# A change to a kernel

A Trainium2 kernel in raw Bass. Each change is traced through the code before it is run; then its result is given, and at the end why.

## The inputs

From the reference program:

~~~python
kernel_name = 'mk_early_fusion_d1_tok_img768_r4_755968'
~~~

The reference program's inputs, by name, type and shape:

~~~text
x: float32 [32, 64, 64, 3]
txt: float32 [32, 32, 192]
L0_tok_W: float32 [768, 192]
L0_tok_b: float32 [192]
L0_tok_pos_emb: float32 [16, 192]
L0_attn_Wq: float32 [192, 192]
L0_attn_bq: float32 [192]
L0_attn_Wk: float32 [192, 192]
L0_attn_bk: float32 [192]
L0_attn_Wv: float32 [192, 192]
L0_attn_bv: float32 [192]
L0_attn_Wo: float32 [192, 192]
L0_attn_bo: float32 [192]
L0_ffn_gate_w: float32 [8, 192]
L0_ffn_w13: float32 [8, 1024, 192]
L0_ffn_w2: float32 [8, 192, 512]
L0_ffn_norm_w: float32 [8, 192]
~~~

## The kernel

This version passes the check below. Parts that the changes do not touch are left out, as marked.

~~~python
from contextlib import ExitStack
import numpy as np
import concourse.bass as bass
from concourse import mybir
F32 = mybir.dt.float32
F32R = mybir.dt.float32r
BF16 = mybir.dt.bfloat16
U32 = mybir.dt.uint32
ALU = mybir.AluOpType
ACT = mybir.ActivationFunctionType
AX = mybir.AxisListType
P = 128
B, IMG, PATCH, CH = 32, 64, 16, 3
NPATCH = (IMG // PATCH) ** 2
PDIM = PATCH * PATCH * CH
PK = PDIM // P
NTXT = 32
S = NPATCH + NTXT
D = 192
D0, D1 = P, D - P
HEADS, HD = 12, 16
N = B * S
HALF = 64
WIDE = HALF + S
GROUPS = 4
GT = 3
GP = 4
NT = GROUPS * GT
NPAIR = GROUPS * GP
GTOK = GT * P
E, H = 8, 512
MH = H // P
CAP = -(-5 * 2 * N // (4 * E))
CC, CR = 4, CAP // 4
ROW = D + E + 2
W_COL, ID_COL, RMS_COL = D, D + E, D + E + 1
SPP = E * CAP // P
FAR = 1.0e5
LN_EPS, RMS_EPS = 1e-5, 1e-6
assert CAP == 480 and N == 1536 and GTOK == 2 * S * GP
ORDER = [0, 2, 1, 3, 8, 10, 4, 6, 5, 7, 9, 11]
VCOLS = np.concatenate([np.arange(h * HD, (h + 1) * HD) for h in ORDER])
SCATTERED = {5: (0,), 6: (1,), 7: (2,), 9: (3,), 10: (4,), 11: (5,), 13: (6, 7), 14: (8,)}
LATE = (9, 10, 11)
BATCHES = [(0, 1, 2), (3, 4, 5), (6, 7, 8), (9,), (10, 11)]
# ... lines 46 to 48 left out
SMALL = SPARE0 + SPP
def shape_constants():
# ... lines 51 to 59 left out
        at = (np.arange(P) + i * P) % S
# ... lines 61 to 67 left out
    experts = np.tile(np.arange(E, dtype=np.float32), (P, 1))
# ... lines 69 to 72 left out
    c["number"] = np.tile(np.arange(CAP, dtype=np.float32), (P, 1))
# ... lines 74 to 76 left out
def front(j):
    i, g = j % GP, j // GP
    first = GT * g
    xt = {0: first + 2, 2: first + 3, 3: first + 4}.get(i)
    qk = xt
    qkt = {0: first + 1, 1: first + 2, 3: first + 3}.get(i)
    keep = lambda t: t if t is not None and 0 <= t < NT else None
    return keep(xt), keep(qk), keep(qkt)
def projected(j):
    i, g = j % GP, j // GP
    t = {2: GT * g, 3: GT * g + 1, 0: GT * g - 1}.get(i)
    return t if t is not None and 0 <= t < NT else None
def last_tile(j):
    return GT * (j // GP) + min(j % GP, GT - 1)
def pairs_for(t):
    return GP * (t // GT) + t % GT + 2
def build(nc, patches, hinit, posb, tokb, tokw, wqkg, wv, wo, wot, gate, w13, w2, normw,
          rope, mask, small, order, number, ident, out):
    slots = nc.dram_tensor("slots", (E * CAP, ROW), F32, kind="Internal").ap()
    with ExitStack() as ctx:
        def sb(name, shape, dt=F32):
            return ctx.enter_context(nc.sbuf_tensor(name, shape, dt))
        def sem(name):
            return ctx.enter_context(nc.semaphore(name))
        idle_sb = sb("idle_sb", [P, 512], BF16)
        ident_sb = sb("ident_sb", [P, P])
        rope_sb = sb("rope_sb", [P, GT, 2, D])
        mask_sb = sb("mask_sb", [P, S])
        maskb_sb = sb("maskb_sb", [P, S], BF16)
        identb_sb = sb("identb_sb", [P, P], BF16)
        small_sb = sb("small_sb", [P, SMALL])
        orderf_sb = sb("orderf_sb", [P, P])
        before_sb = sb("before_sb", [P, P], BF16)
        every_sb = sb("every_sb", [P, P], BF16)
        place_sb = sb("place_sb", [P, GTOK])
        mean_sb = sb("mean_sb", [P, P])
        tokw_all = sb("tokw_all", [P, PK * D])
        tokw_sb = tokw_all[:, :].rearrange("p (k d) -> p k d", k=PK)
        first_rows = tokw_all[0:CR, 0:CC * ROW].rearrange("p (c r) -> p c r", c=CC)
        number_sb = sb("number_sb", [P, CAP])
        slotf = sb("slotf", [P, 2 * len(LATE)])
        lowest = sb("lowest", [P, len(LATE)])
        posb_sb = sb("posb_sb", [P, D])
        tokb_sb = sb("tokb_sb", [P, D])
        ptok_sb = sb("ptok_sb", [P, GROUPS, D])
        wqkg0_sb = sb("wqkg0_sb", [P, 2 * D + E])
        wqkg1_sb = sb("wqkg1_sb", [D1 + 1, 2 * D + E])
        wv0_sb = sb("wv0_sb", [P, D])
        wv1_sb = sb("wv1_sb", [D1 + 1, D])
        wo0_sb = sb("wo0_sb", [P, D + E])
# ... lines 127 to 153 left out
        xT0 = sb("xT0", [P, 2, GTOK])
        xT1 = sb("xT1", [D1 + 1, 2, GTOK])
        parts_sb = sb("parts_sb", [P, len(LATE) * 2 * P])
        rc = parts_sb[:, 0:2 * D]
        rs = parts_sb[:, 2 * D:4 * D]
        zx = parts_sb[:, :].rearrange("p (q d) -> p q d", q=len(LATE))
        qp = sb("qp", [P, 416])
        kk = sb("kk", [P, 2 * P])
        qT_sb = sb("qT_sb", [P, 2 * 3 * GTOK])
        qT = qT_sb[:, :].rearrange("p (a n k) -> p a n k", a=2, n=3)
        place1 = qT_sb[:, 0:len(LATE) * CAP].rearrange("p (q c) -> p q c", q=len(LATE))
        vbd = sb("vbd", [P, 2, 2, HEADS // 2, 2, HD + 1])
        sm = sb("sm", [P, HEADS * S])
        mx = sb("mx", [P, HEADS])
        pr = sb("pr", [P, 2, HEADS, HALF])
        pT = sb("pT", [P, 2, HEADS // 2, WIDE])
        rden = sb("rden", [P, HEADS])
        att = sb("att", [P, 2, D])
        oT0 = sb("oT0", [P, 2, GTOK])
        oT1 = sb("oT1", [D1 + 1, 2, GTOK])
        st2 = sb("st2", [P, 6])
        mv2 = sb("mv2", [P, 2, 2])
        vp = sb("vp", [P, 2, 2])
        pw = sb("pw", [P, NT, 2])
        rows = sb("rows", [P, NT, ROW])
        gx = sb("gx", [P, NT, E])
        lg = sb("lg", [P, NT, E])
        top = sb("top", [P, NT, E])
        choice = sb("choice", [P, NT, E], U32)
        chosen = sb("chosen", [P, GT, 2])
        hot = sb("hot", [P, GT, 2, E])
        hots = sb("hots", [P, GT, E], BF16)
        count = sb("count", [P, E])
        pos = sb("pos", [P, GT, E])
        posk = sb("posk", [P, GT, 2, E])
        pk = sb("pk", [P, GT * 2])
        base = sb("base", [P, GT * 2])
        over = sb("over", [P, GT * 2])
        gapd = sb("gapd", [P, GT])
        ratio = sb("ratio", [P, GT])
        total = sb("total", [P, GT])
        wts = sb("wts", [P, GT, 2])
        wk = sb("wk", [P, GT, 2, E])
        slot = sb("slot", [P, NT * 2], U32)
        wah = sb("wah", [P, 2, 2 * H], F32R)
        wal = sb("wal", [P, 2, 2 * H], F32R)
        wbh = sb("wbh", [P, 2, 2 * H], F32R)
        wbl = sb("wbl", [P, 2, 2 * H], F32R)
        w2_sb = sb("w2_sb", [P, 2, MH, D])
        nw0_sb = sb("nw0_sb", [P, E])
        nw1_sb = sb("nw1_sb", [P, E])
        z0h = sb("z0h", [P, 2, CAP], F32R)
        z0l = sb("z0l", [P, 2, CAP], F32R)
        z1 = sb("z1", [P, 2, CAP], F32R)
        tok = sb("tok", [CR, E, CC], U32)
        sc = [ctx.enter_context(nc.psum_tensor(f"scores{i}", [P, 2, 512], F32)) for i in range(2)]
        b4 = ctx.enter_context(nc.psum_tensor("bank4", [P, 512], F32))
        b5 = ctx.enter_context(nc.psum_tensor("bank5", [P, 512], F32))
        b6 = ctx.enter_context(nc.psum_tensor("bank6", [P, 512], F32))
        b7 = ctx.enter_context(nc.psum_tensor("bank7", [P, 512], F32))
        up_bank = [sc[0][:, 0, :], sc[0][:, 1, :], sc[1][:, 0, :], sc[1][:, 1, :]]
        s_idle = sem("idle_operand_ready")
        s_patch = sem("patches_in"); s_patch_rest = sem("other_patches_in")
        s_tokw = sem("tokw_in"); s_posb = sem("posb_in"); s_tokb = sem("tokb_in"); s_posum = sem("pos_bias_sum")
        s_h0 = sem("first_text_in"); s_h = sem("other_text_in")
        s_ident = sem("ident_in"); s_small = sem("small_in")
        s_wqkg = [sem("wqkg0_in"), sem("wqkg1_in")]
        s_rope = [sem(f"rope_phase{i}_in") for i in range(GT)]
        s_mask = sem("mask_in"); s_order = sem("order_in")
        s_wv = [sem("wv0_in"), sem("wv1_in")]
        s_wo = [sem("wo0_in"), sem("wo1_in")]
        s_wot = [sem("wot0_in"), sem("wot1_in")]
        s_gatew = [sem("gate0_in"), sem("gate1_in")]
# ... lines 227 to 236 left out
        s_xn = sem("xn_ready"); s_xt = sem("xn_turned"); s_xT = sem("xT_ready")
        s_qkp = sem("qk_product"); s_std = sem("std1_ready"); s_rot = sem("rope_parts")
        s_k = sem("k_ready"); s_q = sem("q_ready")
        s_kt = sem("k_turned"); s_qt = sem("q_turned"); s_kbd = sem("keys_ready"); s_qT = sem("qT_ready")
        s_vp = sem("v_product"); s_v = sem("v_ready")
        s_sc = sem("scores"); s_mx = sem("maximum_ready"); s_sh = sem("scores_shifted"); s_exp = sem("exp_ready")
        s_pt = sem("probs_turned"); s_pT = sem("pT_ready")
        s_pv = sem("values_product"); s_den = sem("denominator"); s_att = sem("attention_ready")
        s_ot = sem("attention_turned"); s_oT = sem("oT_ready"); s_proj = sem("projection")
        s_res = sem("residual_added"); s_lg = sem("logits_ready"); sC = sem("vector_step_C"); s_st2 = sem("statistics2"); s_diff = sem("logit_difference"); s_asg = sem("assign_step")
        s_vp2 = sem("variance2_ready"); s_pw = sem("rstd2_rms_ready"); s_row = sem("row_ready")
        s_top = sem("logits_sorted"); s_choice = sem("choice_ready")
        sR = sem("vector_step_R"); s_hots = sem("hots_ready"); s_pos = sem("positions"); s_posr = sem("positions_read")
        s_gap = sem("logit_gap"); s_ratio = sem("ratio_ready"); s_slot = sem("slot_ready")
        s_disp = sem("slots_written")
        s_raw = [sem("w13_in_even"), sem("w13_in_odd")]; s_w2 = [sem("w2_in_even"), sem("w2_in_odd")]
        s_nw = [sem(f"norm_w{i}_in") for i in range(3)]
        s_zs = [sem(f"rows_of_expert{e}_in") for e in range(E)]
        s_zn = sem("z_scaled"); s_zt = sem("z_turned"); s_zh = sem("z_high"); s_z = sem("z_ready")
        s_wh = sem("weights_high"); s_wl = sem("weights_rest")
        s_up = sem("up_product"); s_silu = sem("silu_ready"); s_hT = sem("hidden_ready")
        s_down = sem("down_product"); s_xw = sem("x_weighted"); s_yw = sem("y_weighted")
        s_tok = sem("token_index"); s_number = sem("numbers_in"); s_first = sem("first_rows_in")
        s_zx = sem("late_z"); s_zxd = sem("late_z_doubled"); s_low = sem("slot_in_first_expert"); s_place1 = sem("late_place"); s_add = sem("added")
        block = ctx.enter_context(nc.Block())
        def parts(e, m):
            return (slice(0, CAP // 2), slice(CAP // 2, CAP)) if (e, m) == (E - 1, MH - 1) else (slice(0, CAP),)
        def place_patches(queue, batches):
            hg = h_all[:, :, :].rearrange("p (g t) d -> p g t d", t=GT)
            for b in batches:
                at = b * S
                queue.dma_start(hg[at % P:at % P + NPATCH, 1:GROUPS, at // P, :],
                                ptok_sb[b * NPATCH:(b + 1) * NPATCH, 1:GROUPS, :]).then_inc(s_ptok_in, 16)
        @block.sync
        def _(sp):
            sp.dma_start(patch_sb[:, :, 0:P], patches[:, :, 0:P]).then_inc(s_patch, 16)
            sp.dma_start(wqkg0_sb[:, :], wqkg[0:P, :]).then_inc(s_wqkg[0], 16)
# ... lines 274 to 288 left out
            for n, lo in enumerate((0, D1)):
                sp.dma_start(nw1_sb[lo:lo + D1, :], normw[P:D, :]).then_inc(s_nw[1 + n], 16)
            sp.wait_ge(s_ptok, GROUPS)
            sp.wait_ge(s_h, 16)
# ... lines 293 to 296 left out
            def load_w13(e):
                at = s_raw[e % 2]
                sp.dma_start(rawa_sb, w13[e * D:e * D + P, :]).then_inc(at, 16)
                for lo in (0, D1):
                    sp.dma_start(rawb_sb[lo:lo + D1, :], w13[e * D + P:(e + 1) * D, :]).then_inc(at, 16)
            def load_w2(e):
                sp.dma_start(w2_sb[:, e % 2, :, :],
                             w2[e * H:(e + 1) * H, :].rearrange("(m p) d -> p m d", p=P)).then_inc(s_w2[e % 2], 16)
# ... lines 305 to 308 left out
            def residual(lo, hi):
                sp.wait_ge(s_row, 2 * hi)
                sp.dma_start(ho[:, lo:hi, :], h_all[:, lo:hi, :]).then_inc(s_h_out, 16)
            def load_rows(e):
                sp.dma_start(zs[:, e, :, :],
                             slots[e * CAP:(e + 1) * CAP, :].rearrange("(c p) r -> p c r", p=CR)).then_inc(s_zs[e], 16)
# ... lines 315 to 333 left out
        def _(pe):
            def stay_warm(n, bank):
                for _ in range(n):
                    pe.matmul(bank[:, :], idle_sb[:, 0:P], idle_sb[:, :], start=True, stop=True)
            def patch_product(g, bank):
                for k in range(PK):
                    mm = pe.matmul(bank[:, 0:D], patch_sb[:, k, g * P:(g + 1) * P], tokw_sb[:, k, :],
                                   start=(k == 0), stop=(k == PK - 1))
                mm.then_inc(s_pe_tok, 1)
            def turn_x(t, bank):
                pe.wait_ge(s_xn, t + 1)
                pe.transpose(bank[:, 0:P], xn[:, 0:D0], ident_sb[:, :])
                pe.transpose(bank[0:D1, P:2 * P], xn[:, D0:D], ident_sb[:, :]).then_inc(s_xt, 1)
            def qk_product(t):
                pe.wait_ge(s_xT, t + 1)
                if t >= 1:
                    pe.wait_ge(s_qT, t)
                g, lo = (t // GT) % 2, (t % GT) * P
                pe.matmul(b4[:, 0:2 * D + E], xT0[:, g, lo:lo + P], wqkg0_sb[:, :], start=True, stop=False)
                pe.matmul(b4[:, 0:2 * D + E], xT1[:, g, lo:lo + P], wqkg1_sb[:, :], start=False, stop=True).then_inc(s_qkp, 1)
            def turn_qk(t):
                pe.wait_ge(s_k, t + 1)
                if t >= 1:
                    pe.wait_ge(s_kbd, 4 * t)
                for n in range(2):
                    mm = pe.transpose(b7[:, n * P:(n + 1) * P], kk[:, n * P:(n + 1) * P], ident_sb[:, :])
                mm.then_inc(s_kt, 1)
                pe.wait_ge(s_q, t + 1)
                for n in range(3):
                    mm = pe.transpose(b4[:, n * P:(n + 1) * P], qp[:, n * P:(n + 1) * P], ident_sb[:, :])
                mm.then_inc(s_qt, 1)
            def v_product(j):
                pe.wait_ge(s_xT, last_tile(j) + 1)
                if j >= 1:
                    pe.wait_ge(s_v, 4 * j)
                g, lo = (j // GP) % 2, (j % GP) * 2 * S
                for x, w, first in ((xT0, wv0_sb, True), (xT1, wv1_sb, False)):
                    for two in range(2):
                        mm = pe.matmul(b5[two * HALF:two * HALF + S, 0:D], x[:, g, lo + two * S:lo + (two + 1) * S],
                                       w[:, :], start=first, stop=not first)
                mm.then_inc(s_vp, 1)
            def scores(j):
                pe.wait_ge(s_qT, last_tile(j) + 1)
# ... lines 377 to 387 left out
                for n in range(3):
                    for two in range(2):
                        for r in range(2):
                            lo, at64, cols = two * HALF, r * HALF, slice(at + two * S, at + (two + 1) * S)
                            mm = pe.matmul(bank[lo:lo + S, r, 2 * n * S:2 * (n + 1) * S], qT[at64:at64 + HALF, g, n, cols],
                                           kbd[at64:at64 + HALF, g, n // 2, :, cols], start=False, stop=(n == 2))
                mm.then_inc(s_sc, 1)
            def turn_probs(j):
                pe.wait_ge(s_exp, j + 1)
                for p in range(HEADS // 2):
                    mm = pe.transpose(sc[j % 2][:, p // 3, (p % 3) * WIDE:(p % 3 + 1) * WIDE],
                                      pr[0:WIDE, j % 2, 2 * p:2 * p + 2, :].rearrange("p a b -> p (a b)"),
                                      ident_sb[0:WIDE, 0:WIDE])
                    if p % 3 == 2:
                        mm.then_inc(s_pt, 1)
            def values(j, b6=b6):
                pe.wait_ge(s_pT, 2 * (j + 1))
# ... lines 405 to 413 left out
                for p in range(HEADS // 2):
                    for two in range(2):
                        lo = two * HALF
                        hi = min(lo + HALF, WIDE)
                        mm = pe.matmul(b6[lo:hi, p * w:(p + 1) * w], pT[:, j % 2, p, lo:hi],
                                       vbd[:, j % 2, two, p, :, :].rearrange("p a b -> p (a b)"), start=True, stop=True)
                mm.then_inc(s_pv, 1)
            def turn_attention(j, b6=b6):
                pe.wait_ge(s_att, j + 1)
                pe.transpose(b6[:, 0:WIDE], att[0:WIDE, j % 2, 0:D0], ident_sb[0:WIDE, 0:WIDE])
                pe.transpose(b6[0:D1, P:P + WIDE], att[0:WIDE, j % 2, D0:D], ident_sb[0:WIDE, 0:WIDE]).then_inc(s_ot, 1)
            def project(t, b6=b6):
                pe.wait_ge(s_oT, pairs_for(t))
                g, lo = (t // GT) % 2, (t % GT) * P
                pe.matmul(b6[:, 0:D + E], oT0[:, g, lo:lo + P], wo0_sb[:, :], start=True, stop=False)
                pe.matmul(b6[:, 0:D + E], oT1[:, g, lo:lo + P], wo1_sb[:, :], start=False, stop=True).then_inc(s_proj, 1)
            def positions(b, bank):
                pe.wait_ge(s_hots, b + 1)
                if b == 0:
                    pe.wait_ge(s_before, 1)
                n = len(BATCHES[b])
                for i in range(n):
                    for q in range(i):
                        pe.matmul(bank[:, i * E:(i + 1) * E], every_sb[:, :], hots[:, q, :], start=(q == 0), stop=False)
                    pe.matmul(bank[:, i * E:(i + 1) * E], before_sb[:, :], hots[:, i, :], start=(i == 0), stop=True)
                for q in range(n):
                    mm = pe.matmul(bank[:, n * E:(n + 1) * E], every_sb[:, :], hots[:, q, :], start=(q == 0), stop=(q == n - 1))
                mm.then_inc(s_pos, 1)
            def turn_first():
                for bank in (b4, b5):
                    pe.matmul(bank[:, 0:CAP], idle_sb[:, 0:P], idle_sb[:, 0:CAP], start=True, stop=False)
                pe.wait_ge(s_zn, 1)
                for n, bank in enumerate((b4, b5)):
                    for c in range(CC):
                        pe.matmul(bank[:, c * CR:(c + 1) * CR], zn[:, c, n * P:(n + 1) * P],
                                  ident_sb[0:CR, 0:CR], start=False, stop=False)
            def place_late():
                last = len(LATE) - 1
                for q in range(last + 1):
                    pe.wait_ge(s_place1, q + 1)
                    pe.wait_ge(s_zxd, q + 1)
                    for n, bank in enumerate((b4, b5)):
                        mm = pe.matmul(bank[:, 0:CAP], zx[:, q, n * P:(n + 1) * P], place1[:, q, :],
                                       start=False, stop=(q == last))
                        if q == last:
                            mm.then_inc(s_zt, 1)
            pe.wait_ge(s_idle, 1)
            stay_warm(10, b6)
# ... lines 462 to 466 left out
            for t in range(GT):
                pe.matmul(sc[t // 2][:, t % 2, 0:D], place_sb[:, t * P:(t + 1) * P], ptok_sb[:, 0, :],
                          start=True, stop=True).then_inc(s_placed, 1)
            stay_warm(5, b6)
            turn_x(0, b7)
# ... lines 472 to 481 left out
            def centre_gate():
                for n in range(2):
                    pe.wait_ge(s_gatew[n], 16)
                pe.matmul(sc[1][:, 0, 0:E], mean_sb[:, :], gate_sb[:, 0, :], start=True, stop=False)
                pe.matmul(sc[1][:, 0, 0:E], mean_sb[0:D1, :], gate_sb[0:D1, 1, :], start=False, stop=True).then_inc(s_gmean, 1)
            def gate_behind_output():
                for n in range(2):
                    pe.wait_ge(s_wot[n], 16)
                for n, (w, cols) in enumerate(((P, slice(0, P)), (D1 + 1, slice(P, D + 1)))):
                    o = b6[0:w, n * E:(n + 1) * E]
                    pe.matmul(o, wot0_sb[:, cols], gatec_sb[:, 0, :], start=True, stop=False)
                    mm = pe.matmul(o, wot1_sb[:, cols], gatec_sb[0:D1, 1, :], start=False, stop=True)
                mm.then_inc(s_wog, 1)
            pe.wait_ge(s_maskb, 1)
            for j in range(NPAIR - 1):
# ... lines 497 to 572 left out
            def turn(e):
                pe.wait_ge(s_zn, e + 1)
                if e >= 1:
                    pe.wait_ge(s_z, 2 * e)
                for n, bank in enumerate((b4, b5)):
                    for c in range(CC):
                        mm = pe.transpose(bank[:, c * CR:(c + 1) * CR], zn[:, c, n * P:(n + 1) * P],
                                          ident_sb[0:CR, 0:CR])
                    mm.then_inc(s_zt, 1)
            def expert(e):
                par = e % 2
                pe.wait_ge(s_wl, 2 * (e + 1))
                pe.wait_ge(s_zh, 2 * e + 1)
                for m in range(MH):
                    q = 2 * (m % 2)
                    if e >= 1 or m >= 2:
                        pe.wait_ge(s_hT, MH * e + m - 1)
                    for r in range(2):
                        cols = slice(r * H + m * P, r * H + (m + 1) * P)
                        o = up_bank[q + r][:, 0:CAP]
                        pe.matmul(o, wah[:, par, cols], z0h[:, par, :], start=True, stop=False)
                        pe.matmul(o, wal[:, par, cols], z0h[:, par, :], start=False, stop=False)
                        if m == 0 and r == 0:
                            pe.wait_ge(s_z, 2 * e + 1)
                        pe.matmul(o, wah[:, par, cols], z0l[:, par, :], start=False, stop=False)
                        if m == 0 and r == 0:
                            pe.wait_ge(s_z, 2 * e + 2)
                        pe.matmul(o, wbh[:, par, cols], z1[:, par, :], start=False, stop=False)
                        mm = pe.matmul(o, wbl[:, par, cols], z1[:, par, :], start=False, stop=True)
                    mm.then_inc(s_up, 1)
                if 1 <= e < E - 1:
                    turn(e + 1)
                pe.wait_ge(s_w2[par], 16 * (e // 2 + 1))
                def down(c, parts, o):
                    for m in parts:
                        mm = pe.matmul(o, hT[:, m, c * CR:(c + 1) * CR], w2_sb[:, par, m, :],
                                       start=(m == 0), stop=(m == MH - 1))
                    return mm
                if e + 1 < E:
                    for c, parts in ((0, (0, 1, 2)), (2, (0, 1, 2)), (0, (3,)), (2, (3,)),
                                     (1, (0, 1, 2, 3)), (3, (0, 1, 2, 3))):
                        if parts[0] == 0 and c == 0:
                            pe.wait_ge(s_hT, MH * e + 3)
                        if parts[0] == 3 and c == 0:
                            pe.wait_ge(s_hT, MH * (e + 1))
                        if parts[0] == 0 and c % 2 == 0 and e >= 1:
                            pe.wait_ge(s_yw, CC * (e - 1) + c + 2)
# ... lines 620 to 622 left out
                        if c % 2 == 1:
                            mm.then_inc(s_down, 1)
                else:
                    banks = (b6, b7, b4, b5)
                    pe.wait_ge(s_yw, CC * e)
                    pe.wait_ge(s_z, 2 * E)
                    for c in range(CC):
                        pe.wait_ge(s_hT, MH * e + (3 if c < 2 else MH + 1))
                        for m in range(MH):
                            if c < 2 and m == MH - 1:
                                pe.wait_ge(s_hT, MH * (e + 1))
                            mm = pe.matmul(banks[c][0:CR, 0:D], hT[:, m, c * CR:(c + 1) * CR], w2_sb[:, par, m, :],
                                           start=(m == 0), stop=(m == MH - 1))
                        mm.then_inc(s_down, 1)
            pe.wait_ge(s_posr, 5)
            for e in range(E):
                expert(e)
        @block.scalar
        def _(act):
            act.dma_start(tokw_sb, tokw).then_inc(s_tokw, 16)
            act.dma_start(ident_sb[:, :], ident).then_inc(s_ident, 16)
            act.dma_start(posb_sb[:, :], posb).then_inc(s_posb, 16)
            act.dma_start(tokb_sb[:, :], tokb).then_inc(s_tokb, 16)
            act.dma_start(h_all[:, 0:GT, :], hinit[:, 0:GT, :]).then_inc(s_h0, 16)
            act.dma_start(small_sb[:, :], small).then_inc(s_small, 16)
            act.dma_start(mask_sb[:, :], mask).then_inc(s_mask, 16)
            act.dma_start(gate_sb[:, 0, :], gate[0:P, :]).then_inc(s_gatew[0], 16)
            act.dma_start(gate_sb[0:D1, 1, :], gate[P:D, :]).then_inc(s_gatew[1], 16)
            act.dma_start(orderf_sb[:, :], order).then_inc(s_order, 16)
            def copy_x(t, bank):
                g, lo = (t // GT) % 2, (t % GT) * P
                act.wait_ge(s_xt, t + 1)
                act.copy(xT0[:, g, lo:lo + P], bank[:, 0:P])
                act.copy(xT1[0:D1, g, lo:lo + P], bank[0:D1, P:2 * P]).then_inc(s_xT, 1)
            def copy_q(t):
                g, lo = (t // GT) % 2, (t % GT) * P
                act.wait_ge(s_qt, t + 1)
                act.copy(qT[:, g, :, lo:lo + P], b4[:, 0:3 * P].rearrange("p (n k) -> p n k", n=3)).then_inc(s_qT, 1)
            def copy_k(t):
                g, lo = (t // GT) % 2, (t % GT) * P
                act.wait_ge(s_kt, t + 1)
                for n in range(4):
                    act.copy(kbd[32 * n:32 * n + 32, g, :, n % 2, lo:lo + P],
                             b7[32 * n:32 * n + 32, 0:2 * P].rearrange("p (b k) -> p b k", b=2)).then_inc(s_kbd, 1)
            def copy_v(j):
                act.wait_ge(s_vp, j + 1)
                if j >= 2:
                    act.wait_ge(s_pv, j - 1)
                for two in range(2):
                    for odd in range(2):
                        row, lo = two * HALF, odd * HALF
                        act.copy(vbd[lo:lo + S, j % 2, two, :, odd, 0:HD],
                                 b5[row:row + S, 0:D].rearrange("p (a b d) -> p a b d", b=2, d=HD)[:, :, odd, :]).then_inc(s_v, 1)
            def exponent(j):
                act.wait_ge(s_sh, j + 1)
                if j >= 2:
                    act.wait_ge(s_pt, 2 * (j - 1))
                act.activation(pr[:, j % 2, :, 0:S], sm[:, :].rearrange("p (h k) -> p h k", k=S), ACT.Exp,
                               scale=HD ** -0.5).then_inc(s_exp, 1)
            def copy_probs(j):
                if j >= 2:
                    act.wait_ge(s_pv, j - 1)
                for r in range(2):
                    act.wait_ge(s_pt, 2 * j + r + 1)
                    act.copy(pT[:, j % 2, 3 * r:3 * r + 3, :].rearrange("p a b -> p (a b)"),
                             sc[j % 2][:, r, 0:3 * WIDE]).then_inc(s_pT, 1)
            def copy_attention(j, b6=b6):
                g, lo = (j // GP) % 2, (j % GP) * 2 * S
                act.wait_ge(s_ot, j + 1)
                for o, rows_, at in ((oT0, P, 0), (oT1, D1, P)):
                    ins = act.copy(o[0:rows_, g, lo:lo + 2 * S].rearrange("p (a b) -> p a b", a=2),
                                   b6[0:rows_, at:at + 2 * HALF].rearrange("p (a b) -> p a b", a=2)[:, :, 0:S])
                ins.then_inc(s_oT, 1)
            def weight(b):
                n = len(BATCHES[b])
                act.wait_ge(s_gap, b + 1)
                act.activation(ratio[:, 0:n], gapd[:, 0:n], ACT.Exp).then_inc(s_ratio, 1)
            def split_high(e, n):
                par = e % 2
                if n == 0:
                    act.wait_ge(s_raw[par], 48 * (e // 2 + 1))
                if e >= 2 and n == 0:
                    act.wait_ge(s_up, MH * (e - 1))
                act.copy((wah, wbh)[n][:, par, :], (rawa_sb, rawb_sb)[n]).then_inc(s_wh, 1)
            act.wait_ge(s_ident, 16)
            act.copy(identb_sb[:, :], ident_sb[:, :])
            act.wait_ge(s_mask, 16)
            act.copy(maskb_sb[:, :], mask_sb[:, :]).then_inc(s_maskb, 1)
            copy_x(0, b7)
            copy_x(1, b5)
# ... lines 713 to 715 left out
            for j in range(NPAIR - 1):
# ... lines 717 to 719 left out
                if j == 1:
                    for n, w in enumerate((P, D1 + 1)):
                        act.wait_ge(s_wo[n], 16)
                        act.wait_ge(s_wog, 1)
                        act.copy((wo0_sb, wo1_sb)[n][:, D:D + E], b6[0:w, n * E:(n + 1) * E]).then_inc(s_wogc, 1)
                if back:
                    copy_probs(j - 1)
                if xt is not None:
                    copy_x(xt, b7 if i == 2 else b5)
                if qkt is not None:
                    copy_q(qkt)
                exponent(j)
                if qkt is not None:
                    copy_k(qkt)
                if i in (1, 2):
                    copy_v(j)
                if i == 1 and j >= GP:
                    weight(j // GP - 1)
                if back:
                    copy_attention(j - 1)
                if i in (0, 3):
                    copy_v(j)
                if j == 0:
                    act.wait_ge(s_ptok, GROUPS)
                    act.wait_ge(s_h, 16)
                    place_patches(act, range(4, GTOK // S))
                    act.wait_ge(s_order, 16)
                    act.copy(before_sb[:, :], orderf_sb[:, :]).then_inc(s_before, 1)
                if j in (GP - 1, 2 * GP - 1):
                    split_high(0, j // GP)
            a, z = NPAIR - 2, NPAIR - 1
            exponent(z)
            copy_probs(a)
            copy_v(z)
            copy_probs(z)
            weight(3)
            copy_attention(a)
            copy_attention(z, b7)
            for q in range(len(LATE)):
                act.wait_ge(s_zx, q + 1)
                act.copy(zx[:, q, D:2 * P], zx[:, q, D0:D]).then_inc(s_zxd, 1)
            def prepare(e):
                par = e % 2
                act.wait_ge(s_zt, 2 * e + 1)
                if e >= 2:
                    act.wait_ge(s_up, MH * (e - 1))
                act.mul(z0h[:, par, :], b4[:, 0:CAP], nw0_sb[:, e:e + 1]).then_inc(s_zh, 1)
                act.wait_ge(s_zt, 2 * e + 2)
                act.mul(z1[:, par, :], b5[:, 0:CAP], nw1_sb[:, e:e + 1]).then_inc(s_zh, 1)
            def weigh_x(e):
                act.wait_ge(s_zs[e], 16)
                if e >= 1:
                    act.wait_ge(s_yw, CC * e)
                for c in range(CC):
                    ins = act.mul(xw[:, c, :], zs[:, e, c, 0:D], zs[:, e, c, W_COL + e:W_COL + e + 1])
                ins.then_inc(s_xw, 1)
            for n in range(3):
                act.wait_ge(s_nw[n], 16)
            weight(4)
            prepare(0)
            for e in range(E):
                for m in range(MH):
                    act.wait_ge(s_up, MH * e + m + 1)
                    if e >= 1 or m >= 2:
                        act.wait_ge(s_hT, MH * e + m - 1)
                    for cols in parts(e, m):
                        act.activation(sg[:, m % 2, cols], up_bank[2 * (m % 2)][:, cols], ACT.Silu).then_inc(s_silu, 1)
                    if e + 1 < E and m < 2:
                        split_high(e + 1, m)
# ... lines 789 to 795 left out
        def _(dve):
# ... lines 797 to 826 left out
            def deviation(tiles, n):
                lo, hi = tiles[0], tiles[-1] + 1
                dve.wait_ge(s_rstd1, n + 1)
                dve.tensor_tensor(std1[:, lo:hi], ve1[:, lo:hi], rstd1[:, lo:hi], ALU.mult).then_inc(s_std, 1)
            def norm1(t):
                if t >= 1:
                    dve.wait_ge(s_xt, t)
                dve.tensor_scalar(xn[:, :], h_all[:, t, :], mv[:, t:t + 1, 0], rstd1[:, t:t + 1],
                                  ALU.subtract, ALU.mult).then_inc(s_xn, 1)
            def rotate(t):
                i = t % GT
# ... lines 838 to 856 left out
            def shift(j):
                dve.wait_ge(s_sc, j + 1)
                if j >= 1:
                    dve.wait_ge(s_exp, j)
                four = sc[j % 2][:, :, 0:6 * S].rearrange("p g (h k) -> p g h k", k=S)
                dve.tensor_reduce(mx[:, :].rearrange("p (g h) -> p g h", g=2), four, AX.X, ALU.max).then_inc(s_mx, 1)
                dve.wait_ge(s_mx, j + 1)
                dve.tensor_tensor(sm[:, :].rearrange("p (g h k) -> p g h k", g=2, k=S), four,
                                  mx[:, :].rearrange("p (g h) -> p g h", g=2).unsqueeze(3).to_broadcast([P, 2, 6, S]),
                                  ALU.subtract).then_inc(s_sh, 1)
            def divide(j, b6=b6):
                dve.wait_ge(s_pv, j + 1)
                o4 = b6[0:WIDE, 0:HEADS * (HD + 1)].rearrange("p (h d) -> p h d", h=HEADS)
                dve.reciprocal(rden[0:WIDE, :], o4[:, :, HD]).then_inc(s_den, 1)
                dve.wait_ge(s_den, j + 1)
                if j >= 2:
                    dve.wait_ge(s_ot, j - 1)
                dve.tensor_tensor(att[0:WIDE, j % 2, :].rearrange("p (h d) -> p h d", h=HEADS), o4[:, :, 0:HD],
                                  rden[0:WIDE, :].unsqueeze(2).to_broadcast([WIDE, HEADS, HD]),
                                  ALU.mult).then_inc(s_att, 1)
            steps = [0]
            def link(ins):
                steps[0] += 1
                ins.then_inc(sC, 1)
                dve.wait_ge(sC, steps[0])
            def split_rest(e, n):
                par = e % 2
                dve.wait_ge(s_wh, 2 * e + n + 1)
                if n == 0:
                    dve.tensor_tensor(wal[:, par, :], rawa_sb, wah[:, par, :].bitcast(F32), ALU.subtract).then_inc(s_wl, 1)
                else:
                    dve.tensor_tensor(wbl[:, par, :], rawb_sb, wbh[:, par, :].bitcast(F32), ALU.subtract).then_inc(s_wl, 1)
            def residual(t, b6=b6):
                dve.wait_ge(s_proj, t + 1)
# ... lines 891 to 906 left out
                dve.tensor_scalar(vp[:, t % 2, 1:2], v, 1.0 + RMS_EPS / 4, LN_EPS * RMS_EPS / 4,
                                  ALU.mult, ALU.add).then_inc(s_vp2, 1)
            def late_z(t):
                q = LATE.index(t)
                dve.wait_ge(s_pw, t + 1)
                dve.tensor_scalar(zx[:, q, 0:D], h_all[:, t, :], mv2[:, t % 2, 0:1], pw[:, t, 1:2],
                                  ALU.subtract, ALU.mult).then_inc(s_zx, 1)
            def late_place(b):
                tiles = BATCHES[b]
                n, q = len(tiles), LATE.index(tiles[0])
                two = slotf[:, 2 * q:2 * (q + n)].rearrange("p (t k) -> p t k", k=2)
                link(dve.tensor_tensor(lowest[:, q:q + n], two[:, :, 0], two[:, :, 1], ALU.min))
                for i in range(n):
                    dve.tensor_scalar(place1[:, q + i, :], number_sb[:, :], lowest[:, q + i:q + i + 1], None,
                                      ALU.is_equal).then_inc(s_place1, 1)
# ... lines 922 to 953 left out
            def norm2(t):
                dve.wait_ge(s_pw, t + 1)
                dve.tensor_scalar(rows[:, t, 0:D], h_all[:, t, :], mv2[:, t % 2, 0:1], pw[:, t, 0:1],
                                  ALU.subtract, ALU.mult).then_inc(s_row, 1)
                dve.scalar_tensor_tensor(rows[:, t, RMS_COL:RMS_COL + 1], pw[:, t, 1:2], vp[:, t % 2, 0:1], pw[:, t, 0:1],
                                         ALU.mult, ALU.mult).then_inc(s_row, 1)
            def pick(b):
                tiles = BATCHES[b]
# ... lines 962 to 970 left out
                dve.tensor_tensor(hots[:, 0:n, :], hot[:, 0:n, 0, :], hot[:, 0:n, 1, :], ALU.add).then_inc(s_hots, 1)
                dve.tensor_tensor(gapd[:, 0:n], top[:, lo:hi, 1], top[:, lo:hi, 0], ALU.subtract).then_inc(s_diff, 1)
            def scale_gap(b):
                tiles = BATCHES[b]
                n, lo, hi = len(tiles), tiles[0], tiles[-1] + 1
                dve.wait_ge(s_diff, b + 1)
                dve.wait_ge(s_pw, hi)
                dve.tensor_tensor(gapd[:, 0:n], gapd[:, 0:n], pw[:, lo:hi, 0], ALU.mult).then_inc(s_gap, 1)
            def route(b):
                pick(b)
                scale_gap(b)
            def assign(b, bank):
# ... lines 983 to 991 left out
                at = 8 * b
                dve.wait_ge(s_asg, at + 1)
                dve.tensor_tensor(posk[:, 0:n, :, :], hot[:, 0:n, :, :],
                                  pos[:, 0:n, :].unsqueeze(2).to_broadcast([P, n, 2, E]), ALU.mult).then_inc(s_asg, 1)
                dve.wait_ge(s_asg, at + 2)
                dve.reciprocal(wts[:, 0:n, 0], total[:, 0:n]).then_inc(s_asg, 1)
                dve.wait_ge(s_asg, at + 3)
                dve.tensor_reduce(pk[:, 0:2 * n], posk[:, 0:n, :, :].rearrange("p a b e -> p (a b) e"), AX.X,
                                  ALU.add).then_inc(s_asg, 1)
                dve.wait_ge(s_asg, at + 4)
                dve.tensor_tensor(wts[:, 0:n, 1], wts[:, 0:n, 0], ratio[:, 0:n], ALU.mult).then_inc(s_asg, 1)
                dve.wait_ge(s_asg, at + 5)
                dve.scalar_tensor_tensor(base[:, 0:2 * n], chosen[:, 0:n, :].rearrange("p a b -> p (a b)"), float(CAP),
                                         pk[:, 0:2 * n], ALU.mult, ALU.add)
                dve.tensor_scalar(over[:, 0:2 * n], pk[:, 0:2 * n], float(CAP), FAR, ALU.is_ge, ALU.mult).then_inc(s_asg, 1)
                dve.wait_ge(s_asg, at + 6)
                dve.tensor_tensor(wk[:, 0:n, :, :], hot[:, 0:n, :, :],
                                  wts[:, 0:n, :].unsqueeze(3).to_broadcast([P, n, 2, E]), ALU.mult).then_inc(s_asg, 1)
                dve.wait_ge(s_asg, at + 7)
                dve.tensor_tensor(slot[:, 2 * lo:2 * hi], over[:, 0:2 * n], base[:, 0:2 * n], ALU.add)
                dve.wait_ge(s_asg, at + 8)
                dve.tensor_tensor(rows[:, lo:hi, W_COL:W_COL + E], wk[:, 0:n, 0, :], wk[:, 0:n, 1, :],
                                  ALU.add).then_inc(s_slot, 1)
# ... lines 1015 to 1041 left out
            def patch_tokens(g, bank):
                dve.wait_ge(s_pe_tok, g + 1)
                dve.tensor_tensor(ptok_sb[:, g, :], bank[:, 0:D], posb_sb[:, :], ALU.add).then_inc(s_ptok, 1)
# ... lines 1045 to 1061 left out
            for j in range(NPAIR - 1):
# ... lines 1063 to 1091 left out
                if j == 0:
                    dve.wait_ge(s_gmean, 1)
                    for n in range(2):
                        w = (P, D1)[n]
                        dve.tensor_tensor(gatec_sb[0:w, n, :], gate_sb[0:w, n, :], sc[1][0:w, 0, 0:E], ALU.subtract).then_inc(s_gatec, 1)
                    patch_tokens(3, sc[1][:, 1, :])
                t = projected(j)
                if t is not None:
                    residual(t)
            last_pairs()
            def scale(e):
                dve.wait_ge(s_zs[e], 16)
                if e >= 1:
                    dve.wait_ge(s_zt, 2 * e)
                dve.tensor_copy(tok[:, e, :], zs[:, e, :, ID_COL]).then_inc(s_tok, 1)
                rms = zs[:, e, :, RMS_COL:RMS_COL + 1]
                dve.tensor_tensor(zn[:, :, 0:D], zs[:, e, :, 0:D], rms.to_broadcast([CR, CC, D]), ALU.mult)
                dve.tensor_tensor(zn[:, :, D:2 * P], zs[:, e, :, D0:D], rms.to_broadcast([CR, CC, D1]),
                                  ALU.mult).then_inc(s_zn, 1)
            def z_rest(e):
                par = e % 2
                dve.wait_ge(s_zh, 2 * e + 1)
                dve.scalar_tensor_tensor(z0l[:, par, :], b4[:, 0:CAP], nw0_sb[:, e:e + 1],
                                         z0h[:, par, :].bitcast(F32), ALU.mult, ALU.subtract).then_inc(s_z, 1)
                dve.wait_ge(s_zh, 2 * e + 2)
                low = z1[D1:P, par, :]
                dve.scalar_tensor_tensor(low, b5[D1:P, 0:CAP], nw1_sb[D1:P, e:e + 1],
                                         low.bitcast(F32), ALU.mult, ALU.subtract).then_inc(s_z, 1)
            def weigh(e, c, o):
                dve.scalar_tensor_tensor(yw[:, c, :], o, zs[:, e, c, W_COL + e:W_COL + e + 1], xw[:, c, :],
                                         ALU.mult, ALU.add).then_inc(s_yw, 1)
            z_rest(0)
            for e in range(E):
                more = e + 1 < E
                for m in range(MH):
                    if e >= 1 and m == 0:
                        dve.wait_ge(s_down, 2 * e)
                    for n, cols in enumerate(parts(e, m)):
                        dve.wait_ge(s_silu, MH * e + m + n + 1)
                        dve.tensor_tensor(hT[:, m, cols], sg[:, m % 2, cols], up_bank[2 * (m % 2) + 1][:, cols],
                                          ALU.mult).then_inc(s_hT, 1)
                    if more and m == (0 if e >= 1 else MH - 1):
                        if e == 0:
                            dve.wait_ge(s_zs[0], 16)
                            dve.tensor_copy(tok[:, 0, :], zs[:, 0, :, ID_COL]).then_inc(s_tok, 1)
                        scale(e + 1)
# ... lines 1138 to 1153 left out
        def _(pool):
            pool.memset(keys[:, 0:4 * 2 * GTOK], 0.0).then_inc(s_kzero, 1)
            def rstd(tiles, n):
                lo, hi = tiles[0], tiles[-1] + 1
                pool.wait_ge(s_var1, n + 1)
                pool.tensor_tensor(rstd1[:, lo:hi], ve1[:, lo:hi], small_sb[:, POW0:POW0 + hi - lo],
                                   ALU.pow).then_inc(s_rstd1, 1)
            def rotated(t):
# ... lines 1162 to 1168 left out
                def four(x):
                    return x[:, 0:P].rearrange("p (j par d) -> p par j d", par=2, d=HD)
                def two(x):
                    return x[:, P:D].rearrange("p (j par d) -> p par j d", par=2, d=HD)
                pool.tensor_tensor(qp[:, 0:288].rearrange("p (par x) -> p par x", x=144)[:, :, 0:P].rearrange(
                    "p par (j x) -> p par j x", x=32)[:, :, :, 0:HD], four(rc), four(rs), ALU.add)
                pool.tensor_tensor(qp[:, 256:416].rearrange("p (par x) -> p par x", x=80)[:, :, 0:64].rearrange(
                    "p par (j x) -> p par j x", x=32)[:, :, :, 0:HD], two(rc), two(rs), ALU.add).then_inc(s_q, 1)
            def power2(t):
                pool.wait_ge(s_vp2, t + 1)
                pool.tensor_tensor(pw[:, t, :], vp[:, t % 2, :], small_sb[:, POW0:POW0 + 2],
                                   ALU.pow).then_inc(s_pw, 1)
            def scatter(t):
                pool.wait_ge(s_slot, [t in tiles for tiles in BATCHES].index(True) + 1)
                pool.wait_ge(s_row, 2 * (t + 1))
                for k in range(2):
                    pool.indirect_dma_start(
                        out=slots, out_offset=bass.IndirectOffsetOnAxis(ap=slot[:, 2 * t + k:2 * t + k + 1], axis=0),
                        in_=rows[:, t, :], in_offset=None,
                        bounds_check=E * CAP - 1, oob_is_err=False).then_inc(s_disp, 16)
            pool.memset(zero_sb[:, 0:SPP // 2, :], 0.0).then_inc(s_zeroed, 1)
            pool.wait_ge(s_small, 16)
# ... lines 1191 to 1220 left out
            pool.tensor_tensor(zn[:, :, D:2 * P], first_rows[:, :, D0:D], rms.to_broadcast([CR, CC, D1]),
                               ALU.mult).then_inc(s_zn, 1)
            power2(NT - 2)
            power2(NT - 1)
# ... lines 1225 to 1228 left out
            for e in range(E):
# ... lines 1230 to 1232 left out
                for c in range(CC):
                    pool.wait_ge(s_yw, CC * e + c + 1)
                    pool.indirect_dma_start(
                        out=out, out_offset=bass.IndirectOffsetOnAxis(ap=tok[:, e, c:c + 1], axis=0),
                        in_=yw[:, c, :], in_offset=None,
                        bounds_check=N + CAP - 1, oob_is_err=True, compute_op=ALU.add).then_inc(s_add, 16)
            pool.wait_ge(s_add, 64 * E)
_INS = ["patches", "hinit", "posb", "tokb", "tokw", "wqkg", "wv", "wo", "wot", "gate", "w13", "w2", "normw",
        "rope", "mask", "small", "order", "number", "ident"]
def kernel(x, txt, L0_tok_W, L0_tok_b, L0_tok_pos_emb, L0_attn_Wq, L0_attn_bq, L0_attn_Wk, L0_attn_bk,
# ... lines 1243 to 1251 left out
    arrays = {
        "patches": flat.transpose(1, 0, 2),
        "hinit": hinit.reshape(NT, P, D).transpose(1, 0, 2),
        "posb": np.tile(a["L0_tok_pos_emb"], (P // NPATCH, 1)),
        "tokb": np.tile(a["L0_tok_b"][None, :], (P, 1)),
# ... lines 1257 to 1271 left out
    for name in _INS:
        arr = np.ascontiguousarray(arrays[name])
        feeds[f"in_{name}"] = arr
        args.append(nc.dram_tensor(f"in_{name}", arr.shape, mybir.dt.from_np(arr.dtype), kind="ExternalInput").ap())
    args.append(nc.dram_tensor("out_rows", (N + CAP, D), F32, kind="ExternalOutput").ap())
# ... lines 1277 to 1280 left out
~~~

## The check

Each version is built for the chip and then run in the instruction-level simulator with its race detector on. The run must end, and the outputs must be finite and agree with the reference within bounds. A version can fail by a data race, a semaphore race, a deadlock, NaN or inf, wrong values, a read of memory that it has not written, or a refusal by the build. The simulator fills memory that was never written with NaN and refuses most reads of bytes that still belong to an earlier tile.

## Change 1, to the kernel above

~~~diff
--- before.py
+++ after.py
@@ -105,7 +105,6 @@
         maskb_sb = sb("maskb_sb", [P, S], BF16)
         identb_sb = sb("identb_sb", [P, P], BF16)
         small_sb = sb("small_sb", [P, SMALL])
-        orderf_sb = sb("orderf_sb", [P, P])
         before_sb = sb("before_sb", [P, P], BF16)
         every_sb = sb("every_sb", [P, P], BF16)
         place_sb = sb("place_sb", [P, GTOK])
@@ -169,6 +168,7 @@
         pT = sb("pT", [P, 2, HEADS // 2, WIDE])
         rden = sb("rden", [P, HEADS])
         att = sb("att", [P, 2, D])
+        orderf_sb = att[:, 0, 0:P]
         oT0 = sb("oT0", [P, 2, GTOK])
         oT1 = sb("oT1", [D1 + 1, 2, GTOK])
         st2 = sb("st2", [P, 6])
@@ -205,6 +205,7 @@
         z0h = sb("z0h", [P, 2, CAP], F32R)
         z0l = sb("z0l", [P, 2, CAP], F32R)
         z1 = sb("z1", [P, 2, CAP], F32R)
+        z1h = sb("z1h", [P, CAP], F32R)
         tok = sb("tok", [CR, E, CC], U32)
         sc = [ctx.enter_context(nc.psum_tensor(f"scores{i}", [P, 2, 512], F32)) for i in range(2)]
         b4 = ctx.enter_context(nc.psum_tensor("bank4", [P, 512], F32))
@@ -252,7 +253,7 @@
         s_raw = [sem("w13_in_even"), sem("w13_in_odd")]; s_w2 = [sem("w2_in_even"), sem("w2_in_odd")]
         s_nw = [sem(f"norm_w{i}_in") for i in range(3)]
         s_zs = [sem(f"rows_of_expert{e}_in") for e in range(E)]
-        s_zn = sem("z_scaled"); s_zt = sem("z_turned"); s_zh = sem("z_high"); s_z = sem("z_ready")
+        s_zn = sem("z_scaled"); s_zt = sem("z_turned"); s_zh = sem("z_high"); s_z1 = sem("z1_high_copied"); s_z = sem("z_ready")
         s_wh = sem("weights_high"); s_wl = sem("weights_rest")
         s_up = sem("up_product"); s_silu = sem("silu_ready"); s_hT = sem("hidden_ready")
         s_down = sem("down_product"); s_xw = sem("x_weighted"); s_yw = sem("y_weighted")
@@ -597,8 +598,11 @@
                         pe.matmul(o, wah[:, par, cols], z0l[:, par, :], start=False, stop=False)
                         if m == 0 and r == 0:
                             pe.wait_ge(s_z, 2 * e + 2)
+                            pe.wait_ge(s_z1, e + 1)
                         pe.matmul(o, wbh[:, par, cols], z1[:, par, :], start=False, stop=False)
-                        mm = pe.matmul(o, wbl[:, par, cols], z1[:, par, :], start=False, stop=True)
+                    for r in range(2):
+                        cols, at = slice(r * H + m * P, r * H + (m + 1) * P), slice(r * D1, (r + 1) * D1)
+                        mm = pe.matmul(up_bank[q + r][:, 0:CAP], wbl[at, par, cols], z1h[at, :], start=False, stop=True)
                     mm.then_inc(s_up, 1)
                 if 1 <= e < E - 1:
                     turn(e + 1)
@@ -648,7 +652,7 @@
             act.dma_start(mask_sb[:, :], mask).then_inc(s_mask, 16)
             act.dma_start(gate_sb[:, 0, :], gate[0:P, :]).then_inc(s_gatew[0], 16)
             act.dma_start(gate_sb[0:D1, 1, :], gate[P:D, :]).then_inc(s_gatew[1], 16)
-            act.dma_start(orderf_sb[:, :], order).then_inc(s_order, 16)
+            act.dma_start(orderf_sb, order).then_inc(s_order, 16)
             def copy_x(t, bank):
                 g, lo = (t // GT) % 2, (t % GT) * P
                 act.wait_ge(s_xt, t + 1)
@@ -744,7 +748,7 @@
                     act.wait_ge(s_h, 16)
                     place_patches(act, range(4, GTOK // S))
                     act.wait_ge(s_order, 16)
-                    act.copy(before_sb[:, :], orderf_sb[:, :]).then_inc(s_before, 1)
+                    act.copy(before_sb[:, :], orderf_sb).then_inc(s_before, 1)
                 if j in (GP - 1, 2 * GP - 1):
                     split_high(0, j // GP)
             a, z = NPAIR - 2, NPAIR - 1
@@ -765,7 +769,8 @@
                     act.wait_ge(s_up, MH * (e - 1))
                 act.mul(z0h[:, par, :], b4[:, 0:CAP], nw0_sb[:, e:e + 1]).then_inc(s_zh, 1)
                 act.wait_ge(s_zt, 2 * e + 2)
-                act.mul(z1[:, par, :], b5[:, 0:CAP], nw1_sb[:, e:e + 1]).then_inc(s_zh, 1)
+                act.mul(z1h[:, :], b5[:, 0:CAP], nw1_sb[:, e:e + 1]).then_inc(s_zh, 1)
+                act.copy(z1[0:D1, par, :], z1h[0:D1, :]).then_inc(s_z1, 1)
             def weigh_x(e):
                 act.wait_ge(s_zs[e], 16)
                 if e >= 1:
@@ -1114,9 +1119,8 @@
                 dve.scalar_tensor_tensor(z0l[:, par, :], b4[:, 0:CAP], nw0_sb[:, e:e + 1],
                                          z0h[:, par, :].bitcast(F32), ALU.mult, ALU.subtract).then_inc(s_z, 1)
                 dve.wait_ge(s_zh, 2 * e + 2)
-                low = z1[D1:P, par, :]
-                dve.scalar_tensor_tensor(low, b5[D1:P, 0:CAP], nw1_sb[D1:P, e:e + 1],
-                                         low.bitcast(F32), ALU.mult, ALU.subtract).then_inc(s_z, 1)
+                dve.scalar_tensor_tensor(z1[D1:P, par, :], b5[D1:P, 0:CAP], nw1_sb[D1:P, e:e + 1],
+                                         z1h[D1:P, :].bitcast(F32), ALU.mult, ALU.subtract).then_inc(s_z, 1)
             def weigh(e, c, o):
                 dve.scalar_tensor_tensor(yw[:, c, :], o, zs[:, e, c, W_COL + e:W_COL + e + 1], xw[:, c, :],
                                          ALU.mult, ALU.add).then_inc(s_yw, 1)
~~~

### Trace

1. The diff, in order.
 - `orderf_sb` loses its own tensor and becomes `att[:, 0, 0:P]`.
 - A new `z1h` [P, 480] F32R has one buffer.
 - A new semaphore `s_z1` is added.
 - In `expert`, a wait on `s_z1` is added. The `wbl` product moves to a second loop over r, reading partitions 64r to 64r+63 of `wbl` and `z1h`.
 - The order DMA and the `before_sb` copy use the new view.
 - `prepare` writes `z1h` from bank 5, then copies its lower 64 partitions to `z1` and increments `s_z1`.
 - `z_rest` reads `z1h[D1:P]` and writes `z1[D1:P, par]`.

2. Alias of `orderf_sb`. S = 16 + 32 = 48 and WIDE = 112. The first printed write of `att[.., 0, ..]` is in `divide(0)`, behind `dve.wait_ge(s_pv, 1)`. Could it land before `act.copy(before_sb[:, :], orderf_sb)` has read? `s_pv` = 1 needs `values(0)`, which waits `s_pT` >= 2. `copy_probs(0)` supplies that at j = 1, after the `j == 0` block on the ScalarE queue, and ScalarE is strict FIFO. The DMA write is awaited by `act.wait_ge(s_order, 16)` in the same block, so both hazards of the alias are ordered. `divide` writes all 112 rows that `turn_attention` reads, so no order value reaches a result. Left-out lines could hold another use of `orderf_sb`; none is printed.

3. Space. 512 B per partition are released and 1920 B added, net 1408 B. The tensors of lines 127 to 153 are left out, so the total cannot be formed.

4. Arithmetic of the split product. `load_w13` puts the same 64 rows of `w13` in both halves of `rawb_sb`, and `nw1_sb` is also loaded in both halves. `zn` columns D to 2P repeat columns D0 to D, so both halves of bank 5 are equal and `z1h[0:64]` equals `z1h[64:128]`. Old: `wbl` times (high + low). New: `wbl` times high only, for r = 0 from rows 0–63 and for r = 1 from rows 64–127. The dropped low-by-low term is of the same kind as `wal` times `z0l`, which the printed code never forms. Values should stay within bounds.

5. Array and PSUM. For m = 0, q = 0: r = 0 fills `up_bank[0]` and r = 1 fills `up_bank[1]`, each opened with start=True and closed by its `wbl` product. The two groups lie in different banks, so one start does not clear the other's bits. The K = 64 products start at partitions 0 and 64, with matching operand partitions. Their row tiles differ, but so do their banks, so the rule in the Trainium skill's PSUM page against two row tiles writing one bank is kept. `s_up` rides on the r = 1 product, and the TensorE page says matmuls complete in program order, so bank 0 is finished too. For m = 3, q = 2 gives banks 2 and 3 likewise.

6. Single-buffered `z1h`, reads by TensorE. Can `prepare(e+1)` overwrite it while expert e still reads? Its explicit `s_up` wait only covers expert e-1. The write also waits `s_zt` >= 2(e+1)+2, however.
 - For e = 1 to 6, `turn(e+1)` stands after the m loop on the PE queue, so its increments follow all `wbl` products of expert e.
 - For e = 0, `turn(1)` needs `s_zn` >= 2. That comes from `scale(1)` at m = 3, behind `s_silu` >= 4 and hence `s_up` >= 4, wherever the unseen call stands.
 No overwrite is left open.

7. Single-buffered `z1h`, read by VectorE. `turn(e+1)` waits `s_z` >= 2(e+1), which includes the second instruction of `z_rest(e)`. For e = 0 this is `s_z` >= 2, for e = 6 it is 14. The next `act.mul` on `z1h` comes later.

8. `z1` producers. The lower half comes from the copy, and the consumer waits `s_z1` >= e+1: 1, 4 and 8 for e = 0, 3 and 7, one increment each. The upper half comes from VectorE after `s_zh` >= 2e+2, which follows ScalarE's `s_up` >= 4(e-1) wait, so the old readers of that parity are done. The VectorE instruction has one PSUM tensor, and all its operands start at partition 64. `s_zh` still gets two increments per expert.

9. The added instruction beside its neighbour on ScalarE. In `prepare(e)`:
 `act.mul(z1h[:, :], b5[:, 0:CAP], nw1_sb[:, e:e + 1]).then_inc(s_zh, 1)`
 `act.copy(z1[0:D1, par, :], z1h[0:D1, :]).then_inc(s_z1, 1)`
 The copy reads partitions 0–63, columns 0–479 of `z1h`, just written by the multiply. Is there a wait between them? `act.wait_ge(s_zt, 2 * e + 2)` stands before the multiply, and nothing stands between the two. At e = 0 the multiply raises `s_zh` to 2, and only VectorE waits for 2; ScalarE never waits on `s_zh` in printed code.

10. Does queue order suffice? FIFO start order is not visibility of the write. The Trainium skill's VectorE page states that same-engine read-after-write is unsafe without a semaphore, measured stale tails of a tile just written, and reports a stale ScalarE accumulator output used as the next scale. It also says AWS's compiler treats such a dependency as needing a semaphore. Printed VectorE code puts a self-wait at each such place: `s_mx` between `tensor_reduce` and `tensor_tensor` in `shift`, `s_den` in `divide`, the `s_asg` chain, and `link`. In step 2 the later write was VectorE's, behind a wait that follows a later ScalarE increment, a different case. Here nothing orders the `z1h` write with the `z1h` read, for any of the eight experts.

11. Forecast. The alias, the single buffer, the row split and the counts of `s_z1` all close. One fault remains: the unwaited read of `z1h` by `act.copy` directly behind the `act.mul` that writes it, met first in `prepare(0)`. It exists on every schedule, as the two are adjacent. Numerical values may still come out right, so the race detector should be what reports it, as a data race in SBUF.

Verdict before the run: it fails with a data race (chance of passing: 7 in 100).

### Result

The version failed with a data race.

~~~text
RaceCondition: Single-core race (core 0)
READ(z1h) without proper synchronization with prior op WRITE(z1h) which is Activation instruction #259, but this READ is only synchronized with Activation instructions through #256.
Prior Instruction I-2408 : ACT Activation wait:S[z_turned]>=2 out=[dt.float32r@z1h_set:[[480, 128], [1, 480]]] in=[dt.float32@bank5_set:[[512, 128], [1, 480]], 0, dt.float32@nw1_sb_set:[[8, 128], [1, 1]], 0] func=ActivationFunctionType.Identity  update:S[z_high]++1
Current Instruction I-2409 : ACT TensorCopy out=[dt.float32r@z1_set:[[960, 64], [1, 480]]] in=[dt.float32r@z1h_set:[[480, 64], [1, 480]]]  update:S[z1_high_copied]++1
~~~

## Trying a fix

Steps 9 and 10 found this. I-2408 is the `z1h` multiply of `prepare(0)` (wait `z_turned`>=2), I-2409 the copy. The repair can supply a ScalarE wait for the multiply's own `s_zh` increment, count 2e+2, between them; no other printed place has the slip.

~~~diff
--- before.py
+++ after.py
@@ -771,4 +771,5 @@
                 act.wait_ge(s_zt, 2 * e + 2)
                 act.mul(z1h[:, :], b5[:, 0:CAP], nw1_sb[:, e:e + 1]).then_inc(s_zh, 1)
+                act.wait_ge(s_zh, 2 * e + 2)
                 act.copy(z1[0:D1, par, :], z1h[0:D1, :]).then_inc(s_z1, 1)
             def weigh_x(e):
~~~

Each `prepare(e)` raises `s_zh` twice, so 2e+2 (2 for e = 0, 16 for e = 7) is reached only when the multiply has completed. Both increments stand before the wait, so it cannot deadlock, and the next one is issued after it. No space or new semaphore is needed. What remains is a fault hidden behind the first: a late `z1h` reuse, or a numerical bound touched by the dropped low-by-low term. Both look unlikely. Chance of passing: 91 in 100.

The patched version passed the check.

The run confirms that the added wait on `s_zh` removes the reported race and that no second fault shows in the simulator; the patched version was not run on a chip. The patch cures the fault: the copy now starts only after the multiply whose result it reads has completed. It gives up only the overlap of those two instructions, and all of the change stays. The printed lines show no other place to mend.

## Why change 1 failed

The deciding rule comes from the message and the Trainium skill's VectorE page: queue order does not make a same-engine read-after-write safe. Before the change ScalarE wrote `z1` and did not read it back in `prepare`; the readers were VectorE, behind `s_zh`, and TensorE, behind `s_z`.

Harm on a chip is plausible but not settled. The page measured stale data for a VectorE tile tail and for a ScalarE accumulator output used as `scale`, not for a plain ScalarE tile copied next. The ScalarE page says back-to-back ACTIVATEs overlap by about 93 ns. This pair on a chip: not run.

The trace in hindsight. The forecast was right, and by the real cause. Steps 9 and 10 decide the case, and they hold.

The patched version keeps the `orderf_sb` alias, the single `z1h`, the dropped low-by-low term and the row split. Its pass settles those doubts for the simulator only; on a chip they are not run. Steps 2 and 3 touched left-out lines and said so. Step 10's "at each such place" is too wide. The waits it names are there, but `norm2` reads `vp` behind `s_pw`, which Pool raises after waiting on VectorE's `s_vp2`. That orders the read through another engine and not by a self-wait.

To carry over. When a change makes one engine write a tile and read it back in a later instruction, look for a wait between the two that cannot pass before the write has completed. It may be on the writer's own increment, on the increment of a later compute instruction of the same engine, or on one that another engine raises after such a wait. A wait placed before the write does not order the read.
